# A change to a kernel

A Trainium2 kernel in raw Bass. Each change is traced through the code before it is run; then its result is given, and at the end why.

## The inputs

The reference program's inputs, by name, type and shape:

~~~text
L0_attn_x: float32 [1, 2048, 128]
L0_attn_W_in_o: float32 [128, 512]
L0_attn_b_in_o: float32 [512]
L0_attn_W_out_o: float32 [256, 128]
L0_attn_b_out_o: float32 [128]
L0_attn_W_in_i: float32 [256, 512]
L0_attn_conv_w: float32 [256, 4]
L0_attn_conv_b: float32 [256]
L0_attn_W_xp: float32 [256, 160]
L0_attn_W_dt: float32 [128, 256]
L0_attn_b_dt: float32 [256]
L0_attn_A_log: float32 [256, 16]
L0_attn_D_skip: float32 [256]
L0_attn_W_out_i: float32 [256, 256]
L0_ffn_ln1_w: float32 [128]
L0_ffn_ln1_b: float32 [128]
L0_ffn_q_w: float32 [128, 128]
L0_ffn_q_b: float32 [128]
L0_ffn_k_w: float32 [128, 128]
L0_ffn_k_b: float32 [128]
L0_ffn_v_w: float32 [128, 128]
L0_ffn_v_b: float32 [128]
L0_ffn_o_w: float32 [128, 128]
L0_ffn_o_b: float32 [128]
L0_ffn_ln2_w: float32 [128]
L0_ffn_ln2_b: float32 [128]
L0_ffn_router_w: float32 [128, 16]
L0_ffn_fc1_w: float32 [16, 128, 512]
L0_ffn_fc1_b: float32 [16, 512]
L0_ffn_fc2_w: float32 [16, 512, 128]
L0_ffn_fc2_b: float32 [16, 128]
L1_attn_Wq: float32 [128, 128]
L1_attn_Wk: float32 [128, 128]
L1_attn_Wv: float32 [128, 128]
L1_attn_Wo: float32 [128, 128]
L1_ffn_router_w: float32 [8, 128]
L1_ffn_experts_bias: float32 [8]
L1_ffn_w1: float32 [8, 128, 256]
L1_ffn_w3: float32 [8, 128, 256]
L1_ffn_w2: float32 [8, 256, 128]
L1_ffn_sw1: float32 [1, 128, 256]
L1_ffn_sw3: float32 [1, 128, 256]
L1_ffn_sw2: float32 [1, 256, 128]
~~~

## The kernel

This version passes the check below. Parts that the changes do not touch are left out, as marked.

~~~python
from contextlib import ExitStack
import concourse.bass as bass
from concourse import mybir
ALU = mybir.AluOpType
ACT = mybir.ActivationFunctionType
AX = mybir.AxisListType
F32 = mybir.dt.float32
BF16 = mybir.dt.bfloat16
I32 = mybir.dt.int32
P = 128
T = 2048
D = 128
NT = T // P
CW = 512
NC = T // CW
DI = 256
NM = DI // P
NS = 16
HALF = T // 2
EPS = 1e-5
NEG = -3.0e38
NH = 16
HD = D // NH
SCORE_SCALE = HD ** -0.5
ROWS = 9 * HD
# ... lines 26 to 28 left out
def ds(i, n):
    return bass.ds(i * n, n)
def program(nc, a, out):
    with ExitStack() as ctx:
        ctx.enter_context(nc.allow_non_contiguous_dma(reason="small per-channel vectors"))
        def sb(name, shape, dt=F32):
            return ctx.enter_context(nc.sbuf_tensor(name, shape, dt))
        def sem(name):
            return ctx.enter_context(nc.semaphore(name))
        arena = sb("arena", [P, 18, T])
        extra = sb("extra", [P, 4112])
        psum_a = ctx.enter_context(nc.psum_tensor("psum_a", [P, T], F32))
        psum_b = ctx.enter_context(nc.psum_tensor("psum_b", [P, T], F32))
        psum_ab = [psum_a, psum_b]
        def slot(i):
            return arena[:, i, :]
        def pair(i):
            return arena[:, i:i + 2, :]
        def tiled(ap):
            return ap.rearrange("p (t d) -> p t d", d=D)
        ident = sb("ident", [P, P])
        ident_bf = sb("ident_bf", [P, P], BF16)
        ones_row = sb("ones_row", [1, P])
        ones_bf = sb("ones_bf", [P, P], BF16)
        tri_bf = sb("tri_bf", [P, P], BF16)
# ... lines 54 to 60 stand in the diff
        w_dt = sb("w_dt", [P, DI])
        w_out_i = sb("w_out_i", [P, NM, DI])
        w_out_o = sb("w_out_o", [P, NM, D])
        vec = sb("vec", [P, 64])
        b_in, conv_b, b_dt, d_skip = vec[:, 0:4], vec[:, 4:6], vec[:, 6:8], vec[:, 8:10]
        conv_w = vec[:, 16:24].rearrange("p (m k) -> p m k", m=NM)
        q_b, k_b, q_b_scaled = vec[:, 24:25], vec[:, 25:26], vec[:, 26:27]
        a_neg = sb("a_neg", [P, NM, NS])
        rows = sb("rows", [P, 7, D])
        b_out_row, ln1_w, ln1_b, v_b_row, o_b_row, ln2_w, ln2_b = (rows[:, i, :] for i in range(7))
        w_att = [sb(f"w_att{i}", [P, 4, D]) for i in range(2)]
        w_raw = sb("w_raw", [P, 4, D])
        stats = sb("stats", [P, NT, 6])
        meanvar = sb("meanvar", [P, NT, 2])
        spread = sb("spread", [P, NT])
        carry = sb("carry", [P, NM, NS])
# ... lines 77 to 80 left out
        consts_ready = sem("consts_ready")
# ... lines 82 to 88 left out
        def normed(name):
            return NC * (NORMS.index(name) + 1)
# ... lines 91 to 96 left out
        def read_turned(e, xT, filled, read):
            for c in range(NC):
                e.wait_ge(filled, c + 1)
                e.activation(xT[:, c * CW:(c + 1) * CW], psum_a[:, c * CW:(c + 1) * CW], ACT.Copy).then_inc(read, 1)
# ... lines 101 to 113 left out
        def norm_dve(e, name, src, dst, affine=None):
            n = NORMS.index(name)
            with e.Fori(0, NC) as c:
                for k in range(4):
                    e.bn_stats(stats[:, bass.ds(4 * c + k, 1), :].rearrange("p a b -> p (a b)"),
                               src[:, ds(4 * c + k, D)]).then_inc(tile_stats, 1)
# ... lines 120 to 125 left out
            e.reciprocal(spread[:, :], spread[:, :]).then_inc(rstd_ready, 1)
            e.wait_ge(rstd_ready, n + 1)
            for c in range(NC):
                for t in range(4 * c, 4 * c + 4):
                    i = e.tensor_scalar(dst[:, t * D:(t + 1) * D], src[:, t * D:(t + 1) * D], meanvar[:, t:t + 1, 0],
                                        spread[:, t:t + 1], ALU.subtract, ALU.mult)
                if affine is not None:
                    chunk = tiled(dst)[:, 4 * c:4 * c + 4, :]
                    for row, op in zip(affine, (ALU.mult, ALU.add)):
                        dve_link(e, i)
                        i = e.tensor_tensor(chunk, chunk, row.unsqueeze(1).to_broadcast([P, 4, D]), op)
                i.then_inc(tile_normed, 1)
            e.wait_ge(tile_normed, normed(name))
        def norm_act(e, name):
            e.wait_ge(var_ready, NORMS.index(name) + 1)
            e.activation(spread[:, :], spread[:, :], ACT.Sqrt).then_inc(std_ready, 1)
        x_tok = slot(0)
        xn, xT = slot(1), slot(2)
        x_proj = [slot(3), slot(4)]
        gate_out = [slot(5), slot(6)]
        xm = extra[:, 0:2 * 2056].rearrange("p (m n) -> p m n", m=NM)
        conv = [slot(7), slot(8)]
        xc = pair(9)
        gate_in = pair(11)
        dtT = slot(3)
        bc32 = arena[0:32, 4, :]
        bc_parts = arena[0:96, 16, :].bitcast(BF16)[:, 0:T]
        delta = pair(7)
        sp_z, sp_w, sp_l = slot(13), slot(14), slot(15)
        du = pair(13)
        dA = [arena[:, 2 + b, :].rearrange("p (m n) -> p m n", m=NM) for b in range(2)]
        dBu = [arena[:, i, :].rearrange("p (m n) -> p m n", m=NM) for i in (4, 1)]
        c_copy = extra[:, 0:HALF]
        hs = arena[:, 15, :].rearrange("p (m n) -> p m n", m=NM)
        hc = arena[:, 17, :].rearrange("p (m n) -> p m n", m=NM)
        out_i = pair(7)
        x1 = slot(1)
# ... lines 163 to 182 left out
        def mamba_loads(e):
            e.dma_start(tiled(x_tok), a["L0_attn_x"].rearrange("b (t p) d -> p (b t) d", p=P)).then_inc(x_loaded, 16)
# ... lines 185 to 202 left out
        def row_of(v):
            return v.rearrange("(a n) -> a n", a=1).to_broadcast([P, v.shape[0]])
        def constants_pool(e):
            for i, (m, v) in enumerate([(ident[:, :], 0.0), (ident_bf[:, :], 0.0), (mask_q[:, :], 0.0),
                                        (tri_bf[:, :], 1.0), (mask_k[:, :], 0.0), (select[:, :, :], 0.0),
                                        (sum_groups[:, :], 0.0), (ones_bf[:, :], 1.0), (ones_row[:, :], 1.0)]):
                e.memset(m, v).then_inc(consts_zeroed, 1)
            e.wait_ge(consts_zeroed, 9)
            for m in (ident, ident_bf):
                e.affine_select(out=m[:, :], in_=m[:, :], compare_op=ALU.not_equal, fill=1.0, base=0,
                                pattern=[[-1, P]], channel_multiplier=1).then_inc(consts_ready, 1)
            e.affine_select(out=mask_q[:, :], in_=mask_q[:, :], compare_op=ALU.is_ge, fill=NEG, base=0,
                            pattern=[[-1, P]], channel_multiplier=1).then_inc(consts_ready, 1)
            e.affine_select(out=tri_bf[:, :], in_=tri_bf[:, :], compare_op=ALU.is_ge, fill=0.0, base=0,
                            pattern=[[1, P]], channel_multiplier=-1).then_inc(consts_ready, 1)
            e.affine_select(out=mask_k[:, :], in_=mask_k[:, :], compare_op=ALU.is_ge, fill=NEG, base=P - CW,
                            pattern=[[1, CW]], channel_multiplier=-1).then_inc(consts_ready, 1)
            for g in range(3):
                e.wait_ge(consts_ready, 5 + g)
                e.affine_select(out=select[32 * g:32 * g + 32, :, :], in_=select[32 * g:32 * g + 32, :, :],
                                compare_op=ALU.not_equal, fill=1.0, base=0,
                                pattern=[[-1, 2 * NS], [0, P]], channel_multiplier=1).then_inc(consts_ready, 1)
            for g in range(4):
# ... lines 226 to 232 stand in the diff
            e.memset(xm[:, :, 0:3], 0.0).then_inc(xm_padded, 1)
            e.wait_ge(mamba_weights_loaded, 16 * MAMBA_LOADS)
            e.wait_ge(tile_normed, normed("ln_a"))
            e.tensor_tensor(tiled(x_tok), tiled(x_tok), b_out_row.unsqueeze(1).to_broadcast([P, NT, D]), ALU.add).then_inc(x_scaled, 1)
            def state(step, first=False):
# ... lines 238 to 241 left out
                e.tensor_tensor(hc[:, 0, :], hs[:, 0, :], c_copy, ALU.mult).then_inc(hc0_done, 1)
            state(0, first=True)
            with e.Fori(1, 2 * NS) as step:
                state(step)
        def mamba_pe(e):
            e.wait_ge(consts_ready, CONSTS)
# ... lines 248 to 252 left out
            def transposes(ps):
                for t in range(NT):
                    i = e.transpose(ps[:, t * P:(t + 1) * P], xn[:, t * P:(t + 1) * P], ident[:, :])
                return i
            def product(lhs, rhs, m=P):
                def emit(ps):
                    for c in range(NC):
                        for k in range(len(lhs)):
                            i = e.matmul(ps[0:m, c * CW:(c + 1) * CW], lhs[k], rhs[k][:, c * CW:(c + 1) * CW],
# ... lines 262 to 280 left out
            for h in range(2):
# ... lines 282 to 284 left out
                def spread_row(r, dst, done):
                    for c in range(2):
                        i = e.matmul(dst[:, c * CW:(c + 1) * CW], select[:, bass.ds(r, 1), :].rearrange("p a b -> p (a b)"),
# ... lines 288 to 302 left out
                def state(n, first=False, ahead=True):
# ... lines 304 to 307 left out
                    if ahead:
# ... lines 309 to 315 left out
                with e.Fori(1, NS - 2) as n:
                    state(n)
                state(NS - 2, ahead=False)
                for m in range(NM):
                    add_y(m, h * NS + NS - 1, False, True)
            def out_tokens(ps):
                for t in range(NT):
                    for k in range(NM):
                        i = e.matmul(ps[:, t * P:(t + 1) * P], out_i[:, k, t * P:(t + 1) * P], w_out_o[:, k, :],
# ... lines 325 to 331 left out
        def mamba_act(e):
# ... lines 333 to 335 left out
            def read(n, dst, func, bias=None, m=P):
                e.wait_ge(piece_filled, n + 1)
                if bias is None:
# ... lines 339 to 341 left out
            read(0, xT, ACT.Copy)
# ... lines 343 to 346 left out
            for m in range(NM):
                read(5 + m, xm[:, m, 3:3 + T], ACT.Copy)
# ... lines 349 to 353 left out
            read(9, dtT, ACT.Copy)
            read(10, bc32, ACT.Copy, m=32)
# ... lines 356 to 367 left out
            def decay(h, n, b, first=False):
                if not first:
                    e.wait_ge(scan_done, 2 * (h * NS + n) - 2)
                for m in range(NM):
                    e.activation(dA[b][:, m, :], delta[:, m, h * HALF:(h + 1) * HALF], ACT.Exp,
                                 scale=a_neg[:, m, bass.ds(n, 1)]).then_inc(dA_ready, 1)
            def copy_c(step, first=False):
# ... lines 375 to 377 left out
                e.activation(c_copy, psum_a[:, HALF:T], ACT.Copy).then_inc(c_copied, 1)
            for h in range(2):
# ... lines 380 to 382 left out
                with e.Fori(1, NS // 2) as i:
# ... lines 384 to 388 left out
        def mamba_dve(e):
# ... lines 390 to 392 left out
            e.tensor_scalar(a_neg[:, :, :], a_neg[:, :, :], -1.0, None, ALU.mult).then_inc(a_ready, 1)
            e.wait_ge(xm_padded, 1)
            e.wait_ge(mamba_weights_loaded, 16 * MAMBA_LOADS)
            for m in range(NM):
                e.wait_ge(piece_freed, 6 + m)
                dve_link(e, e.tensor_scalar(conv[m], xm[:, m, 0:T], conv_w[:, m, 0:1], conv_b[:, m:m + 1], ALU.mult, ALU.add))
                for k in range(1, 4):
                    i = e.scalar_tensor_tensor(conv[m], xm[:, m, k:k + T], conv_w[:, m, k:k + 1], conv[m], ALU.mult, ALU.add)
# ... lines 401 to 421 left out
            e.tensor_tensor(du, delta, xc, ALU.mult).then_inc(du_ready, 1)
            e.wait_ge(du_ready, 1)
            for h in range(2):
                cols = slice(h * HALF, (h + 1) * HALF)
                def weighted_input(n, b):
                    e.wait_ge(b_spread, h * NS + n + 1)
                    e.tensor_tensor(dBu[b], du[:, :, cols], psum_a[:, 0:HALF].unsqueeze(1).to_broadcast([P, NM, HALF]),
                                    ALU.mult).then_inc(dBu_done, 1)
                def state(n, b, first=False, last=False):
# ... lines 431 to 435 left out
                    for m in range(NM):
                        e.wait_ge(dA_ready, 2 * step + m + 1)
                        start = 0.0 if h == 0 else carry[:, m, bass.ds(n, 1)]
                        e.tensor_tensor_scan(hs[:, m, :], dA[b][:, m, :], dBu[b][:, m, :], start, ALU.mult, ALU.add).then_inc(scan_done, 1)
                    if not last:
                        weighted_input(n + 1, 1 - b)
                    e.wait_ge(scan_done, 2 * step + 2)
                    if h == 0:
                        e.tensor_copy(carry[:, :, bass.ds(n, 1)], hs[:, :, HALF - 1:HALF])
# ... lines 445 to 447 left out
                    e.tensor_tensor(hc[:, 1, :], hs[:, 1, :], psum_a[:, HALF:T], ALU.mult).then_inc(hc1_done, 1)
# ... lines 449 to 451 left out
                with e.Fori(1, NS // 2 - 1) as i:
# ... lines 453 to 455 left out
                state(NS - 1, 1, last=True)
                e.wait_ge(y_added, (h + 1) * 2 * NS)
                for m in range(NM):
                    i = e.scalar_tensor_tensor(hs[:, m, :], xc[:, m, cols], d_skip[:, m:m + 1],
                                               psum_b[:, m * HALF:(m + 1) * HALF], ALU.mult, ALU.add)
                    dve_link(e, i)
                e.tensor_tensor(gate_in[:, :, cols], hs, gate_in[:, :, cols], ALU.mult).then_inc(yg_ready, 1)
                e.wait_ge(yg_ready, h + 1)
            for m in range(NM):
                e.wait_ge(piece_filled, 14 + m)
                e.tensor_tensor(out_i[:, m, :], psum_ab[(13 + m) % 2][:, :], gate_out[m], ALU.mult).then_inc(piece_freed, 1)
# ... lines 467 to 471 left out
        GROUPS = []
# ... lines 473 to 479 left out
                           (c, [(4 * c + 2, 2 * P, 0, P), (4 * c + 3, P, 2 * P, P)])]
        NG = len(GROUPS)
        NP = NG // 2
        LAST = [max(g for g in range(NG) if GROUPS[g][0] == c) for c in range(NC)]
        FIRST = [min(g for g in range(NG) if GROUPS[g][0] == c) for c in range(NC)]
# ... lines 485 to 491 stand in the diff
            queue += [("max", n, 2) for n in range(AHEAD_MAX)] if early else []
            if maxima:
                queue.insert(min(found + 3, len(queue)), ("maxrow", 0, 1))
            for t in range(NG):
# ... lines 496 to 535 stand in the diff
            s = Attention()
            s.xT_filled = sem(f"att{L}_xT_filled")
            s.xT_read = sem(f"att{L}_xT_read")
            s.qkv_filled = sem(f"att{L}_qkv_filled")
            s.qkv_read = sem(f"att{L}_qkv_read")
            s.qk_split = sem(f"att{L}_qk_split")
            s.parts_stored = sem(f"att{L}_parts_stored")
            s.ring_filled = sem(f"att{L}_ring_filled")
            s.ring_freed = sem(f"att{L}_ring_freed")
            s.scores_filled = sem(f"att{L}_scores_filled")
            s.exp_done = sem(f"att{L}_exp_done")
            s.context_done = sem(f"att{L}_context_done")
            s.context_read = sem(f"att{L}_context_read")
            s.maxrow_split = sem(f"att{L}_maxrow_split")
            s.maxrow_turned = sem(f"att{L}_maxrow_turned")
            s.value_staged = sem(f"att{L}_value_staged")
            s.staging_set = sem(f"att{L}_staging_set")
# ... lines 553 to 559 left out
            s.recip_ready = sem(f"att{L}_recip_ready")
            s.maxrow_stored = sem(f"att{L}_maxrow_stored")
            s.m_loaded = [sem(f"att{L}_m_loaded{b}") for b in range(2)]
            s.e_loaded = [sem(f"att{L}_e_loaded{b}") for b in range(2)]
            s.maxrow_loaded = [sem(f"att{L}_maxrow_loaded{b}") for b in range(2)]
            s.q_dram = nc.dram_tensor(f"q_parts{L}", [NH, 3, HD, T], BF16).ap()
            s.k_dram = nc.dram_tensor(f"k_parts{L}", [NH, 5, HD, T], BF16).ap()
            s.m_dram = nc.dram_tensor(f"max_rows{L}", [2, 3 * QT, P], BF16).ap()
            s.xn, s.xT = x_in, slot(3)
            s.q_parts = arena[:, 4:6, :].rearrange("p a n -> p (a n)").bitcast(BF16).rearrange("p (i n) -> p i n", i=4)
            s.k_parts = arena[:, 6:8, :].rearrange("p a n -> p (a n)").bitcast(BF16).rearrange("p (i n) -> p i n", i=4)
            s.full, s.rest = [slot(8), slot(16)], slot(9)
            s.v = slot(10)
            s.ctx, s.ctxT = slot(11), slot(3)
# ... lines 574 to 586 stand in the diff
            s.norm = norm
            return s
# ... lines 589 to 594 stand in the diff
                e.dma_start(s.q_dram[:, i, :, :],
                            s.q_parts[:, i, :]).then_inc(s.parts_stored, 16)
            e.wait_ge(s.qk_split, 2)
            for i in range(5):
                e.dma_start(s.k_dram[:, i, :, :], s.k_parts[:, i % 3, :]).then_inc(s.parts_stored, 16)
            e.wait_ge(s.parts_stored, 8 * 16)
            e.wait_ge(s.ones_set, 1)
            def load(q, k, h, b, done):
                for r in range(3):
                    e.dma_start(q[24 * r:24 * r + 24, b, :],
                                s.q_dram[bass.ds(h, 1), :, :, :].rearrange("a i d t -> (a i d) t")).then_inc(done, 16)
                    e.dma_start(k[24 * r:24 * r + 24, b, :],
                                s.k_dram[bass.ds(h, 1), r:r + 3, :, :].rearrange("a i d t -> (a i d) t")).then_inc(done, 16)
            def maxrow(h, b):
# ... lines 609 to 611 left out
                e.dma_start(s.eq[ROWS:ROWS + 3, b, :], s.m_dram[b, :, :].rearrange("(i t) p -> i (t p)", i=3)).then_inc(s.maxrow_loaded[b], 16)
            def step(h, b, load_max=True):
                e.wait_ge(s.context_done, NP * h + 2)
                load(s.eq, s.ek, h + 1, 1 - b, s.e_loaded[1 - b])
                maxrow(h + 1, 1 - b)
                if load_max:
                    load(s.mq, s.mk, h + 3, 1 - b, s.m_loaded[1 - b])
            load(s.mq, s.mk, 0, 0, s.m_loaded[0])
            load(s.mq, s.mk, 1, 1, s.m_loaded[1])
            load(s.eq, s.ek, 0, 0, s.e_loaded[0])
            maxrow(0, 0)
            load(s.mq, s.mk, 2, 0, s.m_loaded[0])
            with e.Fori(0, NH // 2 - 2) as i:
                step(2 * i, 0)
                step(2 * i + 1, 1)
            for h in range(NH - 4, NH - 1):
                step(h, h % 2, load_max=h + 3 < NH)
        def att_pool(e, s):
# ... lines 630 to 640 stand in the diff
            stage(0, 0)
            stage(1, 1)
            with e.Fori(1, NH // 2) as i:
                later(2 * i, 0)
                later(2 * i + 1, 1)
        def att_pe(e, s):
            if s.wt_raw is not None:
# ... lines 648 to 664 left out
            e.sem_inc(s.ring_filled, AHEAD)
            e.sem_inc(s.context_done, 2)
            def ring_wait(at):
                e.wait_ge(s.ring_freed, at - NB + 1)
            def ring_piece(h, b, n, x):
                ps, kind, k = ring(n), x[0], x[1]
                if kind == "max":
                    i, c = MAX_PIECES[k]
                    width = min(CW, (i + 1) * P - c * CW)
                    diagonal = c == i // 4
                    m = e.matmul(ps[:, 0:width], s.mq[0:ROWS, b, i * P:(i + 1) * P], s.mk[0:ROWS, b, c * CW:c * CW + width],
                                 start=True, stop=not diagonal)
                    if diagonal:
                        m = e.matmul(ps[:, width - P:width], ident_bf[:, :], mask_q[:, :], start=False, stop=True)
                else:
                    e.wait_ge(s.maxrow_split, h + 1)
                    m = e.transpose(ps[:, 0:64].bitcast(BF16), s.mparts[:, :], ident_bf[:, :])
                m.then_inc(s.ring_filled, 1)
            def scores_group(h, b, g):
                c, blocks = GROUPS[g]
                e.wait_ge(s.exp_done, NG * h + g + 1)
                for j, width, at, masked in blocks:
                    ps = psum_a[:, (g % 2) * HALF + at:(g % 2) * HALF + at + width]
                    m = e.matmul(ps, s.ek[0:ROWS + 3, b, j * P:(j + 1) * P], s.eq[0:ROWS + 3, b, (c + 1) * CW - width:(c + 1) * CW],
                                 start=True, stop=not masked)
                    if masked:
                        m = e.matmul(ps[:, 0:masked], ident_bf[:, :], mask_k[:, CW - masked:CW], start=False, stop=True)
                m.then_inc(s.scores_filled, 1)
            def context(h, b, p):
                c = GROUPS[2 * p][0]
                e.wait_ge(s.exp_done, NG * h + 2 * p + 4)
                if 2 * p == FIRST[c]:
                    e.wait_ge(s.context_read, NC * h + c + 1)
                for g in (2 * p, 2 * p + 1):
                    for j, width, at, masked in GROUPS[g][1]:
                        k = j % 4
# ... lines 701 to 720 stand in the diff
                            e.wait_ge(s.value_staged, h + 1)
# ... lines 722 to 750 stand in the diff
            e.wait_ge(s.ctx_read, 1)
            for t in range(NT):
                i = e.matmul(psum_b[:, t * P:(t + 1) * P], s.ctxT[:, t * P:(t + 1) * P], s.w[:, 3, :], start=True, stop=True)
            i.then_inc(s.out_filled, 1)
        def att_act(e, s):
            if s.wt_raw is not None:
                e.wait_ge(s.weights_turned, 1)
                e.activation(s.w[:, :, :].rearrange("p a n -> p (a n)"), psum_b[:, 0:4 * P], ACT.Copy).then_inc(s.weights_read, 1)
            read_turned(e, s.xT, s.xT_filled, s.xT_read)
            for n, (scale, bias) in enumerate(((SCORE_SCALE, q_b_scaled), (1.0, k_b))):
# ... lines 761 to 763 left out
                else:
                    e.activation(s.full[n], psum_ab[1 - n][:, :], ACT.Copy, scale=scale).then_inc(s.qkv_read, 1)
            if s.L == 1:
                e.wait_ge(s.qkv_filled, 3)
                e.activation(s.v, psum_b[:, :], ACT.Copy).then_inc(s.qkv_read, 1)
# ... lines 769 to 797 stand in the diff
            for n, parts in enumerate((s.q_parts, s.k_parts)):
                e.wait_ge(s.qkv_read, n + 1)
                dve_link(e, e.tensor_copy(parts[:, 0, :], s.full[n]))
                dve_link(e, e.tensor_tensor(s.rest, s.full[n], parts[:, 0, :], ALU.subtract))
                dve_link(e, e.tensor_copy(parts[:, 1, :], s.rest))
                e.tensor_tensor(parts[:, 2, :], s.rest, parts[:, 1, :], ALU.subtract).then_inc(s.qk_split, 1)
                e.wait_ge(s.qk_split, n + 1)
            if s.L == 0:
                e.wait_ge(s.qkv_filled, 3)
                e.tensor_tensor(tiled(s.v), tiled(psum_b[:, :]), v_b_row.unsqueeze(1).to_broadcast([P, NT, D]), ALU.add).then_inc(s.qkv_read, 1)
            e.wait_ge(s.qkv_read, 3)
            dve_link(e, e.memset(s.mpart, NEG))
            dve_link(e, e.memset(s.mparts, 0.0))
            e.sem_inc(s.ring_freed, AHEAD)
# ... lines 812 to 819 stand in the diff
                    width = min(CW, (i + 1) * P - c * CW)
                    e.tensor_reduce(s.mpart[:, i, c:c + 1], ps[:, 0:width], AX.X, ALU.max).then_inc(s.ring_freed, 1)
                    if x[1] == len(MAX_PIECES) - 1:
                        e.wait_ge(s.ring_freed, number + 1)
                        link(h, 0, e.tensor_reduce(s.mneg, s.mpart, AX.X, ALU.max, negate=True))
                        link(h, 1, e.tensor_copy(s.mparts[:, 0:16], s.mneg))
                        link(h, 2, e.tensor_tensor(s.mrest, s.mneg, s.mparts[:, 0:16], ALU.subtract))
                        link(h, 3, e.tensor_copy(s.mparts[:, 16:32], s.mrest))
                        e.tensor_tensor(s.mparts[:, 32:48], s.mrest, s.mparts[:, 16:32], ALU.subtract).then_inc(s.maxrow_split, 1)
                elif x[0] == "maxrow":
# ... lines 830 to 852 stand in the diff
        hidden2 = slot(2)
        att0 = attention(0, slot(2), "ln_b1", w_att[0], None)
        h_biased = sem("h_biased")
        ln1_scaled = sem("ln1_scaled")
        hidden2_ready = sem("hidden2_ready")
        ATT_LOADS = 16
        def attention_loads(e):
            names = ("q", "k", "v", "o")
            for i, n in enumerate(names):
# ... lines 862 to 867 left out
        def wide(row):
            return row.unsqueeze(1).to_broadcast([P, NT, D])
        def att0_before_dve(e):
            norm_dve(e, "ln_b", x1, hidden)
            e.wait_ge(attention_weights_loaded, 16 * ATT_LOADS)
            e.tensor_scalar(q_b_scaled, q_b, SCORE_SCALE, None, ALU.mult)
            norm_dve(e, "ln_b1", hidden, att0.xn, affine=(ln1_w, ln1_b))
        def att0_before_pool(e):
            e.wait_ge(attention_weights_loaded, 16 * ATT_LOADS)
            e.wait_ge(tile_normed, normed("ln_b1"))
            e.tensor_tensor(tiled(hidden), tiled(hidden), wide(o_b_row), ALU.add).then_inc(h_biased, 1)
# ... lines 879 to 883 left out
        def top_two(e, link, logits, picks, E, expert_ids, largest, second, spare, spare2, index):
            def wide_e(v):
                return v.unsqueeze(2).to_broadcast([P, NT, E])
            source = logits
            for k, value in enumerate((largest, second)):
                link(e, e.tensor_reduce(value, source, AX.X, ALU.max))
                link(e, e.tensor_tensor(spare, source, wide_e(value), ALU.is_equal))
                link(e, e.scalar_tensor_tensor(spare, spare, -64.0, expert_ids, ALU.mult, ALU.add))
                link(e, e.tensor_reduce(index, spare, AX.X, ALU.min))
                link(e, e.tensor_scalar(index, index, 64.0, None, ALU.add))
                link(e, e.tensor_tensor(picks[k], expert_ids, wide_e(index), ALU.is_equal))
                if k == 0:
                    link(e, e.scalar_tensor_tensor(spare2, picks[0], NEG, logits, ALU.mult, ALU.add))
                    source = spare2
        xt, xtT = slot(3), slot(4)
# ... lines 899 to 907 left out
        got = [slot(9), slot(10)]
# ... lines 909 to 920 left out
        before = cut(2560, 512).rearrange("p (t s e) -> p t s e", s=2, e=E0)
        largest, second, index, total, = (cut(3072 + 16 * i, 16) for i in range(4))
# ... lines 923 to 926 left out
        zeros = sb("zeros", [P, 1024])
# ... lines 928 to 944 left out
        x2 = slot(1)
# ... lines 946 to 953 left out
        def moe0_sync(e):
# ... lines 955 to 958 left out
            def weights(x, b):
                e.dma_start(fc1[:, b, :], a["L0_ffn_fc1_w"][bass.ds(x, 1), :, :].rearrange("a d f -> (a d) f")).then_inc(fc_loaded[b], 16)
                e.dma_start(fc2[:, b, :, :], a["L0_ffn_fc2_w"][bass.ds(x, 1), :, :].rearrange("a (k p) n -> p (a k) n", p=P)).then_inc(fc_loaded[b], 16)
            def inputs(x, b):
                e.dma_start(x_exp[:, b, :, :], xin_dram[bass.ds(x * CAP, CAP), :].rearrange("(s p) d -> p s d", p=P)).then_inc(x_exp_loaded[b], 16)
            def store(x, b):
                e.wait_ge(y_exp_ready, x + 1)
                e.dma_start(eout_dram[bass.ds(x * CAP, CAP), :].rearrange("(s p) d -> p s d", p=P), y_exp[:, b, :, :]).then_inc(y_exp_stored[b], 16)
# ... lines 967 to 978 left out
            with e.Fori(0, E0 // 2 - 1) as i:
# ... lines 980 to 983 left out
        def moe0_pool(e):
# ... lines 985 to 987 left out
            e.iota(ids_int, pattern=[[0, NT], [1, E0]], base=0, channel_multiplier=0).then_inc(moe_iota, 1)
            e.iota(dump_int, pattern=[[P, NT], [T, 2]], base=DUMP, channel_multiplier=1).then_inc(moe_iota, 1)
            e.wait_ge(routed, 1)
            e.wait_ge(dram_zeroed, ZEROED)
            for t in range(NT):
                for k in range(2):
                    e.indirect_dma_start(out=xin_dram, out_offset=bass.IndirectOffsetOnAxis(ap=scatter_int[:, 2 * t + k:2 * t + k + 1], axis=0),
# ... lines 995 to 997 left out
            for t in range(NT):
                for k in range(2):
                    e.indirect_dma_start(out=got[k][:, t * D:(t + 1) * D], out_offset=None, in_=eout_dram,
                                         in_offset=bass.IndirectOffsetOnAxis(ap=gather_int[:, 2 * t + k:2 * t + k + 1], axis=0)).then_inc(gathered[t // 4], 16)
        def moe0_pe(e):
# ... lines 1003 to 1014 left out
            def up(x, pair, b, first=False):
                ps = psum_ab[b]
                e.wait_ge(x_exp_loaded[b], 16 * (pair + 1))
                for s in range(ST):
                    i = e.transpose(ps[:, s * P:(s + 1) * P], x_exp[:, b, s, :], ident[:, :])
                i.then_inc(x_exp_turned, 1)
                e.wait_ge(fc_loaded[b], 32 * (pair + 1))
                e.wait_ge(x_exp_read, x + 1)
                for k in range(KF):
                    i = e.matmul(ps[:, CW + k * CAP:CW + (k + 1) * CAP], fc1[:, b, k * P:(k + 1) * P], x_expT[:, b, :], start=True, stop=True)
                i.then_inc(h_filled, 1)
            def down(x, b):
                ps = psum_ab[b]
                e.wait_ge(h_ready, x + 1)
                for s in range(ST):
                    o = ps[:, 3 * CW + s * P:3 * CW + (s + 1) * P]
                    e.matmul(o, ones_row[:, :], fc2_b[:, ds(x, D)], start=True, stop=False)
# ... lines 1032 to 1034 left out
            with e.Fori(0, E0 // 2) as i:
# ... lines 1036 to 1039 left out
        def moe0_act(e):
# ... lines 1041 to 1043 left out
            e.activation(fc1_b, psum_b[:, CW:CW + E0 * KF], ACT.Copy).then_inc(fc1_b_read, 1)
# ... lines 1045 to 1047 left out
            def hidden_units(x, b):
                e.wait_ge(h_filled, x + 1)
                for k in range(KF):
                    i = e.activation(h_exp[:, b, k, :], psum_ab[b][:, CW + k * CAP:CW + (k + 1) * CAP], ACT.Gelu,
                                     bias=fc1_b[:, bass.ds(x * KF + k, 1)])
                i.then_inc(h_ready, 1)
            with e.Fori(0, E0 // 2) as i:
                hidden_units(2 * i, 0)
                hidden_units(2 * i + 1, 1)
        def moe0_dve(e):
# ... lines 1058 to 1063 left out
            top_two(e, dve_link, logits, [picks[:, :, k, :] for k in range(2)], E0, expert_ids, largest, second, spare, spare2, index)
            e.tensor_copy(picks_bf, picks.rearrange("p t s e -> p (t s e)")).then_inc(picks_ready, 1)
            def wide_e(v):
                return v.unsqueeze(2).to_broadcast([P, NT, E0])
# ... lines 1068 to 1076 left out
            dve_link(e, e.tensor_tensor(place[:, :, 1, :], place[:, :, 1, :], total.unsqueeze(1).to_broadcast([P, NT, E0]), ALU.add))
            flat = [v.rearrange("p t s e -> p (t s e)") for v in (place, picks)]
            dve_link(e, e.scalar_tensor_tensor(flat[1], flat[0], CAP + 0.5, flat[1], ALU.is_lt, ALU.mult))
# ... lines 1080 to 1103 left out
            def expert(x, pair, b):
                ps = psum_ab[b]
                e.wait_ge(x_exp_turned, x + 1)
                e.tensor_copy(x_expT[:, b, :], ps[:, 0:CAP]).then_inc(x_exp_read, 1)
            def outputs(x, pair, b, first=False):
                e.wait_ge(y_filled, x + 1)
                if not first:
                    e.wait_ge(y_exp_stored[b], 16 * pair)
                e.tensor_scalar(y_exp[:, b, :, :], psum_ab[b][:, 3 * CW:3 * CW + CAP].rearrange("p (s d) -> p s d", d=D),
                                1.0 - 0.2, None, ALU.mult).then_inc(y_exp_ready, 1)
# ... lines 1114 to 1178 left out
        def moe1_pool(e):
            e.wait_ge(x3_ready, 1)
            e.iota(ids1_int, pattern=[[0, NT], [1, E1]], base=0, channel_multiplier=0).then_inc(moe1_iota, 1)
        def moe1_pe(e):
# ... lines 1183 to 1191 left out
            def gate_up(c, b, u, first):
                ps = psum_ab[c % 2]
# ... lines 1194 to 1206 left out
            def next_unit(c, b, u, first=False):
                if c == 0:
                    e.wait_ge(expert_loaded[b], 48 * (next_unit.pair + 1))
# ... lines 1210 to 1237 left out
        def moe1_act(e):
# ... lines 1239 to 1241 left out
            e.activation(router1_w, psum_b[:, CW:CW + E1], ACT.Copy).then_inc(router1_read, 1)
# ... lines 1243 to 1254 left out
        def moe1_dve(e):
# ... lines 1256 to 1274 left out
            def product(c, u, first=False):
# ... lines 1276 to 1278 left out
                e.tensor_tensor(prod[:, c % 2, :, :].rearrange("p k n -> p (k n)"), silu_g[:, c % 2, :],
                                psum_ab[c % 2][:, KH * CW:2 * KH * CW], ALU.mult).then_inc(prod_ready, 1)
# ... lines 1281 to 1301 left out
        def _(e):
# ... lines 1303 to 1309 left out
            for c in range(NC):
                e.wait_ge(unit_added, UNITS - NC + c + 1)
                e.dma_start(out.rearrange("b (t p) d -> p (b t) d", p=P)[:, 4 * c:4 * c + 4, :],
                            tiled(x3)[:, 4 * c:4 * c + 4, :]).then_inc(out_stored, 16)
# ... lines 1314 to 1377 left out
~~~

## The check

Each version is built for the chip and then run in the instruction-level simulator with its race detector on. The run must end, and the outputs must be finite and agree with the reference within bounds. A version can fail by a data race, a semaphore race, a deadlock, NaN or inf, wrong values, a read of memory that it has not written, or a refusal by the build. The simulator fills memory that was never written with NaN and refuses most reads of bytes that still belong to an earlier tile. The race detector takes semaphore waits and drains, with what follows from them, as order. Queue order serves between TensorE's matmuls and transposes, except in the row-tile case below; on another engine it does not order a compute instruction's write after an earlier compute instruction's read, whatever the distance. It also counts as data races, when nothing orders them, two engines on one PSUM bank and 32-partition quadrant, reads included; two matmuls from different row tiles of one tiling mode into one bank and quadrant; and two Pool instructions in which different Q7 cores both read or both write the same 16 partitions, the cores being counted from each operand's start partition. A wait on an engine's compute instruction covers its earlier compute instructions. Most reads of SBUF or PSUM bytes last written under another tensor's name are refused, padding included.

## Change 1, to the kernel above

~~~diff
--- before.py
+++ after.py
@@ -54,7 +54,7 @@
         mask_q = sb("mask_q", [P, P], BF16)
         mask_k = sb("mask_k", [P, CW], BF16)
         select = sb("select", [96, 2 * NS, P], BF16)
-        sum_groups = sb("sum_groups", [P, HD + 1])
+        sum_groups = sb("sum_groups", [P, 2 * (HD + 1)])
         w_in_o = sb("w_in_o", [P, 2 * DI])
         w_in_i = sb("w_in_i", [P, NM, 2 * DI])
         w_xp = sb("w_xp", [P, NM, P + 2 * NS])
@@ -226,7 +226,7 @@
                 e.wait_ge(consts_ready, 8 + g)
                 e.affine_select(out=sum_groups[32 * g:32 * g + 32, :], in_=sum_groups[32 * g:32 * g + 32, :],
                                 compare_op=ALU.not_equal, fill=1.0, base=0,
-                                pattern=[[-1, HD + 1]], channel_multiplier=1).then_inc(consts_ready, 1)
+                                pattern=[[-1, 2 * (HD + 1)]], channel_multiplier=1).then_inc(consts_ready, 1)
         CONSTS = 12
         def mamba_pool(e):
             e.wait_ge(consts_ready, CONSTS)
@@ -485,7 +485,7 @@
         MAX_PIECES = [(i, c) for i in range(QT) for c in range(i // 4 + 1)]
         NB = 3
         AHEAD_MAX = 16
-        def step_order(maxima=True, early=True, scores=True):
+        def step_order(turns, maxima=True, early=True, scores=True):
             order = []
             queue = [("max", n, 1) for n in range(AHEAD_MAX, len(MAX_PIECES))] if maxima else []
             found = len(queue)
@@ -496,40 +496,40 @@
                 g = t + 2
                 if g < NG or scores:
                     order.append(("scores", g % NG, g // NG))
-                if t < NG - 1:
-                    order += queue[0:2]
-                    del queue[0:2]
+                share = 2 if t < NG - 2 else 1 if t == NG - 2 else 0
+                order += queue[0:share]
+                del queue[0:share]
                 if t % 2:
                     order.append(("context", t // 2, 0))
                     for c in range(NC - 1):
-                        if t // 2 == LAST[c] // 2 + 1:
+                        if turns and t // 2 == LAST[c] // 2 + 1:
                             order.append(("turn", c, 0))
-            return order + queue + [("turn", NC - 1, 0)]
+            return order + queue + ([("turn", NC - 1, 0)] if turns else [])
         def ring_of(order):
-            return [x for x in order if x[0] in ("max", "maxrow", "turn")]
-        ORDER = step_order()
-        RING = ring_of(ORDER)
-        NR = len(RING)
-        assert NR % NB == 0
-        ORDERS = {NH - 2: step_order(early=False), NH - 1: step_order(maxima=False, early=False, scores=False)}
-        RINGS = {h: ring_of(ORDERS[h]) for h in ORDERS}
+            return [x for x in order if x[0] in ("max", "maxrow", "turn", "skip")]
+        ORDERS = [step_order(turns=False), step_order(turns=True)]
+        ORDERS[1] += [("skip", 0, 0)] * (-(len(ring_of(ORDERS[0])) + len(ring_of(ORDERS[1]))) % NB)
+        RINGS = [ring_of(order) for order in ORDERS]
+        PAIR = sum(len(ring) for ring in RINGS)
+        PAIRS = NH // 2
+        LAST_ORDERS = [step_order(turns=False, early=False), step_order(turns=True, maxima=False, early=False, scores=False)]
+        LAST_RINGS = [ring_of(order) for order in LAST_ORDERS]
         FIRST_RING = ([("max", n, 1) for n in range(len(MAX_PIECES))] + [("max", n, 2) for n in range(3)] + [("maxrow", 0, 1)]
                       + [("max", n, 2) for n in range(3, AHEAD_MAX)])
-        AHEAD = 2 * NR - len(FIRST_RING)
-        def first_piece(h):
-            if isinstance(h, int) and h < 0:
-                return AHEAD
-            if isinstance(h, int) and h == NH - 1:
-                return NR * NH + len(RINGS[NH - 2])
-            return (h + 2) * NR
-        def ring_order(h):
-            return RINGS.get(h, RING) if isinstance(h, int) else RING
-        def turned(h, c):
-            return first_piece(h) + ring_order(h).index(("turn", c, 0)) + 1
-        def phase(h):
-            return first_piece(h) % NB if isinstance(h, int) else 0
-        def loaded(count, pair, h, b, ahead):
-            return count * (((h + ahead) // 2 if pair is None else pair + (b + ahead) // 2) + 1)
+        AHEAD = NB + -len(FIRST_RING) % NB
+        START = AHEAD + len(FIRST_RING)
+        def is_last(pair):
+            return isinstance(pair, int) and pair == PAIRS - 1
+        def order_of(pair, b):
+            return (LAST_ORDERS if is_last(pair) else ORDERS)[b]
+        def rings_of(pair):
+            return LAST_RINGS if is_last(pair) else RINGS
+        def first_piece(pair, b):
+            return START + pair * PAIR + b * len(rings_of(pair)[0])
+        def phase(pair, b):
+            return (START + b * len(rings_of(pair)[0])) % NB
+        def turned(pair, c):
+            return first_piece(pair, 1) + rings_of(pair)[1].index(("turn", c, 0)) + 1
         class Attention:
             pass
         def attention(L, x_in, norm, w_cols, wt_raw):
@@ -574,13 +574,13 @@
             s.mq, s.mk, s.eq, s.ek = (slot(12 + i).bitcast(BF16).rearrange("p (b n) -> p b n", b=2) for i in range(4))
             s.pt = pair(16).rearrange("p a n -> p (a n)").rearrange("p (b n) -> p b n", b=4)
             s.vs = extra[:, 0:1024].rearrange("p (b t c) -> p b t c", b=2, c=32)
-            s.oe = extra[:, 1024:2048].rearrange("p (b n) -> p b n", b=2)
+            s.oe = slot(9).rearrange("p (c n) -> p c n", c=NC)
             s.mpart = extra[:, 2048:2112].rearrange("p (t c) -> p t c", c=4)
             s.mneg = extra[:, 2112:2128]
             s.mrest = extra[:, 2128:2144]
             s.mparts = extra[:, 2320:2384].bitcast(BF16)
             s.mrow = extra[0:48, 2176:2304].bitcast(BF16).rearrange("p (b n) -> p b n", b=2)
-            s.recip = extra[:, 2304:2312].rearrange("p (b t) -> p b t", b=2)
+            s.recip = extra[:, 2304:2320].rearrange("p (b t k) -> p b t k", b=2, k=2)
             s.w = w_cols
             s.wt_raw = wt_raw
             s.L = L
@@ -589,6 +589,8 @@
         def ring(n):
             return psum_b[:, (n % NB) * CW:(n % NB + 1) * CW]
         context_bank = psum_b[:, NB * CW:(NB + 1) * CW]
+        def ones_column(b):
+            return b * (HD + 1) + HD
         def att_sync(e, s):
             e.wait_ge(s.qk_split, 1)
             for i in range(3):
@@ -630,11 +632,13 @@
             e.wait_ge(s.xT_read, NC)
             e.memset(s.ek[64:ROWS + 3, :, :], 1.0).then_inc(s.ones_set, 1)
             e.wait_ge(s.ones_set, 1)
-            e.memset(s.vs[:, :, :, HD + 1:32], 0.0).then_inc(s.staging_set, 1)
-            e.memset(s.vs[:, :, :, HD:HD + 1], 1.0).then_inc(s.staging_set, 1)
+            e.memset(s.vs[:, :, :, :], 0.0).then_inc(s.staging_set, 1)
+            e.wait_ge(s.staging_set, 1)
+            for b in range(2):
+                e.memset(s.vs[:, b, :, ones_column(b):ones_column(b) + 1], 1.0).then_inc(s.staging_set, 1)
             e.wait_ge(s.qkv_read, 3)
             def stage(h, b):
-                e.tensor_copy(s.vs[:, b, :, 0:HD], tiled(s.v)[:, :, bass.ds(h * HD, HD)]).then_inc(s.value_staged, 1)
+                e.tensor_copy(s.vs[:, b, :, ones_column(b) - HD:ones_column(b)], tiled(s.v)[:, :, bass.ds(h * HD, HD)]).then_inc(s.value_staged, 1)
             def later(h, b):
                 e.wait_ge(s.context_done, NP * (h - 1) + 2)
                 stage(h, b)
@@ -701,20 +705,19 @@
                         m = e.matmul(context_bank[32 * k:32 * k + 32, CW - width:CW], s.vs[:, b, j, :], s.pt[:, g % 4, at:at + width],
                                      start=(j < 4), stop=(j >= 4 * c), skip_group_check=True)
                 m.then_inc(s.context_done, 1)
-            def turn(h, c, n):
-                e.wait_ge(s.context_read, NC * h + c + 2)
+            def turn(pair, c, n):
+                e.wait_ge(s.context_read, NC * (2 * pair + 1) + c + 2)
                 for t in range(4):
-                    m = e.matmul(ring(n)[:, 16 * t:16 * t + HD + 1], s.oe[:, c % 2, t * P:(t + 1) * P], sum_groups[:, :],
+                    m = e.matmul(ring(n)[:, 32 * t:32 * t + 2 * (HD + 1)], s.oe[:, c, t * P:(t + 1) * P], sum_groups[:, :],
                                  start=True, stop=True)
                 m.then_inc(s.ring_filled, 1)
-            def step(h, b, pair=None, order=ORDER):
-                idx = 0
-                for x in order:
-                    kind, k, ahead = x
+            def step(pair, b):
+                h, idx = 2 * pair + b, 0
+                for kind, k, ahead in order_of(pair, b):
                     if kind == "scores":
                         if ahead and k == 0:
-                            e.wait_ge(s.e_loaded[1 - b], loaded(96, pair, h, b, 1))
-                            e.wait_ge(s.maxrow_loaded[1 - b], loaded(16, pair, h, b, 1))
+                            e.wait_ge(s.e_loaded[1 - b], 96 * (pair + b + 1))
+                            e.wait_ge(s.maxrow_loaded[1 - b], 16 * (pair + b + 1))
                         scores_group(h + ahead, (b + ahead) % 2, k)
                     elif kind == "context":
                         if k == 0:
@@ -722,29 +725,31 @@
                         context(h, b, k)
                     else:
                         if kind == "max" and ahead == 2 and k == 0:
-                            e.wait_ge(s.m_loaded[b], loaded(96, pair, h, b, 2))
-                        ring_wait(first_piece(h) + idx)
-                        if kind == "turn":
-                            turn(h, k, phase(h) + idx)
+                            e.wait_ge(s.m_loaded[b], 96 * (pair + 2))
+                        ring_wait(first_piece(pair, b) + idx)
+                        if kind == "skip":
+                            e.sem_inc(s.ring_filled, 1)
+                        elif kind == "turn":
+                            turn(pair, k, phase(pair, b) + idx)
                         else:
-                            ring_piece(h + ahead, (b + ahead) % 2, phase(h) + idx, x)
+                            ring_piece(h + ahead, (b + ahead) % 2, phase(pair, b) + idx, (kind, k))
                         idx += 1
             e.wait_ge(s.m_loaded[0], 96)
-            for k, x in enumerate(FIRST_RING):
-                if x == ("max", 0, 2):
+            for n, (kind, k, ahead) in enumerate(FIRST_RING):
+                if (kind, k, ahead) == ("max", 0, 2):
                     e.wait_ge(s.m_loaded[1], 96)
-                ring_wait(AHEAD + k)
-                ring_piece(x[2] - 1, (x[2] - 1) % 2, AHEAD + k, x)
+                ring_wait(AHEAD + n)
+                ring_piece(ahead - 1, ahead - 1, AHEAD + n, (kind, k))
             e.wait_ge(s.e_loaded[0], 96)
             e.wait_ge(s.maxrow_loaded[0], 16)
             scores_group(0, 0, 0)
             scores_group(0, 0, 1)
-            with e.Fori(0, NH // 2 - 1) as i:
-                step(2 * i, 0, pair=i)
-                step(2 * i + 1, 1, pair=i)
-            step(NH - 2, 0, order=ORDERS[NH - 2])
-            step(NH - 1, 1, order=ORDERS[NH - 1])
-            e.wait_ge(s.ring_freed, first_piece(NH - 1) + NC)
+            with e.Fori(0, PAIRS - 1) as i:
+                step(i, 0)
+                step(i, 1)
+            step(PAIRS - 1, 0)
+            step(PAIRS - 1, 1)
+            e.wait_ge(s.ring_freed, turned(PAIRS - 1, NC - 1))
             for t in range(NT):
                 i = e.transpose(psum_a[:, t * P:(t + 1) * P], s.ctx[:, t * P:(t + 1) * P], ident[:, :])
             i.then_inc(s.ctx_turned, 1)
@@ -769,29 +774,28 @@
             e.wait_ge(s.qkv_read, 3)
             e.sem_inc(s.exp_done, 2)
             e.sem_inc(s.context_read, 1)
-            def read_context(h, c):
-                e.wait_ge(s.context_done, NP * h + LAST[c] // 2 + 3)
-                e.wait_ge(s.ring_filled, turned(h, c - 2) if c >= 2 else turned(h - 1, c + 2))
-                e.activation(s.oe[:, c % 2, :], context_bank, ACT.Copy).then_inc(s.context_read, 1)
+            def read_context(pair, c):
+                e.wait_ge(s.context_done, NP * (2 * pair) + LAST[c] // 2 + 3)
+                e.wait_ge(s.ring_filled, turned(pair - 1, c))
+                e.activation(s.oe[:, c, :], context_bank, ACT.Copy).then_inc(s.context_read, 1)
             def exp_group(h, g):
                 width = sum(w for _, w, _, _ in GROUPS[g][1])
                 e.wait_ge(s.scores_filled, NG * h + g + 1)
                 e.wait_ge(s.context_done, NP * h + g // 2 + 1)
                 e.activation(s.pt[:, g % 4, 0:width], psum_a[:, (g % 2) * HALF:(g % 2) * HALF + width], ACT.Exp).then_inc(s.exp_done, 1)
-            def step(h, last=False):
+            def step(pair, b, last=False):
                 for g in range(2, NG + 2):
                     if g < NG or not last:
-                        exp_group(h + g // NG, g % NG)
-                    for c in range(NC):
-                        if g == LAST[c] + 2:
-                            read_context(h, c)
+                        exp_group(2 * pair + b + g // NG, g % NG)
+                    if b == 0 and g - 2 in LAST:
+                        read_context(pair, LAST.index(g - 2))
             exp_group(0, 0)
             exp_group(0, 1)
-            with e.Fori(0, NH // 2 - 1) as i:
-                step(2 * i)
-                step(2 * i + 1)
-            step(NH - 2)
-            step(NH - 1, last=True)
+            with e.Fori(0, PAIRS - 1) as i:
+                step(i, 0)
+                step(i, 1)
+            step(PAIRS - 1, 0)
+            step(PAIRS - 1, 1, last=True)
             e.wait_ge(s.ctx_turned, 1)
             e.activation(s.ctxT, psum_a[:, :], ACT.Copy).then_inc(s.ctx_read, 1)
         def att_dve(e, s, finish):
@@ -812,8 +816,8 @@
             def link(h, k, ins):
                 ins.then_inc(s.split_step, 1)
                 e.wait_ge(s.split_step, 4 * h + k + 1)
-            def ring_read(step, b, idx, x):
-                ps, h, number = ring(phase(step) + idx), step + x[2], first_piece(step) + idx
+            def ring_read(pair, b, ps, number, x):
+                h = 2 * pair + b + x[2]
                 e.wait_ge(s.ring_filled, number + 1)
                 if x[0] == "max":
                     i, c = MAX_PIECES[x[1]]
@@ -830,23 +834,34 @@
                     e.tensor_copy(s.mrow[:, (b + 1) % 2, :], ps[0:48, 0:64].bitcast(BF16)).then_inc(s.maxrow_turned, 1)
                     e.wait_ge(s.maxrow_turned, h + 1)
                     e.sem_inc(s.ring_freed, 1)
+                elif x[0] == "skip":
+                    e.sem_inc(s.ring_freed, 1)
                 else:
                     c = x[1]
-                    got = ps[:, 0:64].rearrange("p (t k) -> p t k", k=16)
-                    e.reciprocal(s.recip[:, c % 2, :], got[:, :, HD]).then_inc(s.recip_ready, 1)
-                    e.wait_ge(s.recip_ready, NC * h + c + 1)
-                    e.tensor_tensor(tiled(s.ctx)[:, 4 * c:4 * c + 4, bass.ds(h * HD, HD)], got[:, :, 0:HD],
-                                    s.recip[:, c % 2, :].unsqueeze(2).to_broadcast([P, 4, HD]), ALU.mult).then_inc(s.ring_freed, 1)
-            def step(h, b):
-                for idx, x in enumerate(ring_order(h)):
-                    ring_read(h, b, idx, x)
-            for k, x in enumerate(FIRST_RING):
-                ring_read(-1, 1, k, x)
-            with e.Fori(0, NH // 2 - 1) as i:
-                step(2 * i, 0)
-                step(2 * i + 1, 1)
-            step(NH - 2, 0)
-            step(NH - 1, 1)
+                    got = ps[:, 0:P].rearrange("p (t k) -> p t k", k=32)[:, :, 0:2 * (HD + 1)].rearrange("p t (g j) -> p t g j", g=2)
+                    e.reciprocal(s.recip[:, c % 2, :, :], got[:, :, :, HD]).then_inc(s.recip_ready, 1)
+                    e.wait_ge(s.recip_ready, NC * pair + c + 1)
+                    e.tensor_tensor(tiled(s.ctx)[:, 4 * c:4 * c + 4, bass.ds(2 * pair * HD, 2 * HD)].rearrange("p t (g j) -> p t g j", g=2),
+                                    got[:, :, :, 0:HD], s.recip[:, c % 2, :, :].unsqueeze(3).to_broadcast([P, 4, 2, HD]),
+                                    ALU.mult).then_inc(s.ring_freed, 1)
+            def add_context(pair, c):
+                e.wait_ge(s.context_done, NP * (2 * pair + 1) + LAST[c] // 2 + 3)
+                e.tensor_tensor(s.oe[:, c, :], s.oe[:, c, :], context_bank, ALU.add).then_inc(s.context_read, 1)
+            def step(pair, b):
+                idx = 0
+                for x in order_of(pair, b):
+                    if x[0] == "context" and b == 1 and 2 * x[1] + 1 in LAST:
+                        add_context(pair, LAST.index(2 * x[1] + 1))
+                    elif x[0] in ("max", "maxrow", "turn", "skip"):
+                        ring_read(pair, b, ring(phase(pair, b) + idx), first_piece(pair, b) + idx, x)
+                        idx += 1
+            for n, x in enumerate(FIRST_RING):
+                ring_read(-1, 1, ring(AHEAD + n), AHEAD + n, x)
+            with e.Fori(0, PAIRS - 1) as i:
+                step(i, 0)
+                step(i, 1)
+            step(PAIRS - 1, 0)
+            step(PAIRS - 1, 1)
             e.wait_ge(s.out_filled, 1)
             finish(e, s)
         hidden = slot(0)
~~~

### Trace

1. The diff, hunk by hunk.
- `sum_groups` widens from 9 to 18 columns, and its `affine_select` pattern widens with it.
- `step_order` gains `turns`, and its piece shares change. `ORDERS`, `RINGS` and `LAST_ORDERS` now go by pair of heads; a "skip" piece, `PAIR`, `AHEAD`, `START`, `first_piece`, `phase` and `turned` are new or rewritten.
- `s.oe` moves to `slot(9)` with four chunks; `s.recip` grows to 16 floats.
- Pool zeroes all of `s.vs`, then sets ones at columns 8 (b=0) and 17 (b=1); `stage` writes the eight columns before these.
- PE: `turn` runs per pair and writes 18 columns at stride 32; "skip" does `e.sem_inc(s.ring_filled, 1)`.
- ACT: `read_context` runs for even heads only.
- DVE: `add_context` adds the odd head from `context_bank` into `s.oe`; the turn reader handles two heads; "skip" does `e.sem_inc(s.ring_freed, 1)`.

2. Constants. With `sum_groups` 18 wide, each 32-partition group gets 1.0 at p = j for j in 0..17. Extra space is 36 bytes per partition. `CONSTS` still counts four selects. Closed.

3. Staging. Does the zero memset of `s.vs` race the ones or the copies? `e.wait_ge(s.staging_set, 1)` stands after the zero memset, so columns 8 and 17 and the staged 0..7 and 9..16 are written after it. `later` waits `NP * (h - 1) + 2`, so with the initial 2 the contexts of head h-2 are done. PE takes `value_staged`, which covers the earlier Pool memsets. Closed by those waits.

4. Ring counts. `QT` is 16 (`s.mrow` has 48 rows for three parts), so `MAX_PIECES` has 4·(1+2+3+4) = 40 entries. The queue is 24 + 16 + 1 maxrow = 41. `ORDERS[0]` has 41 ring pieces; `ORDERS[1]` has 41 + 4 turns = 45. The sum is 86, and -86 % 3 = 1, so one skip is appended right after `("turn", 3, 0)`. `RINGS` lengths are 41 and 46, and `PAIR` = 87.
`FIRST_RING` has 40+3+1+13 = 57, so `AHEAD` = 3 and `START` = 60. Phases: b=0 gives 0; b=1 gives 101 % 3 = 2; the last pair's b=1 gives 85 % 3 = 1, and 60+609+25 = 694 is also 1 mod 3. PE and DVE agree.

5. Loads. `e_loaded[1 - b]` waits 96·(pair+b+1): b=0 needs head 2p+1, load p+1 of buffer 1; b=1 needs head 2p+2, load p+2 of buffer 0. `m_loaded[b]` waits 96·(pair+2) for head 2(p+1)+b. Both match the loads in `att_sync`.

6. Context bank. `LAST` comes out as 1, 5, 11, 19; part of `GROUPS` is left out. PE starts chunk c of head h on `context_read` ≥ 4h+c+1. ACT supplies four increments for the even head and DVE four for the odd one, after an initial 1. Can the two engines' increments cross? DVE's add waits `context_done` of the odd head, whose context waited for ACT's reads; ACT's next read waits for a context that waited for DVE's adds. They are serialised, and the bank is never touched by two engines at once. Closed.

7. `s.oe`. ACT overwrites chunk c on `ring_filled` ≥ `turned(pair - 1, c)`. For pair 0 that is 60-87+41+idx+1 = 15+idx, at most 59, reached by 60 after `FIRST_RING`. DVE's add follows ACT's copy through `context_read`, PE and `context_done`. `s.rest` shares `slot(9)`, but its last DVE use precedes `qk_split`, the stores and the loads. Closed for the printed users.

8. Turn reader. `got` views four blocks of 32, the 18 written columns split as 2×9; column 8 of each is the sum. The product has three free dims and one PSUM input, and the PSUM page permits one. `recip[c % 2]` is rewritten two turns later; the wait on `recip_ready` for the turn between covers the earlier product. Closed. `s.recip` at 2304:2320 ends where `s.mparts` starts.

9. Deadlock. At `add_context(p, 0)` DVE waits for the odd head's context 0. PE before that emits pieces whose slots DVE has already freed in the same order. At the end PE emits context 9, four leftover maxima, turn 3, skip; DVE adds chunk 3, then reads those. No cycle appears.

10. The skip on PE, pair 0. `first_piece(0, 1)` = 101. Turn 3 is index 44, number 145; the skip is number 146. The turn's last matmul does `m.then_inc(s.ring_filled, 1)`, taking the count from 145 to 146. DVE reads that turn after `e.wait_ge(s.ring_filled, number + 1)`, that is 146.
The skip first does `ring_wait(146)`: `ring_freed` ≥ 144, so pieces through 143 are freed. Turn 145 is not among them. Then comes `e.sem_inc(s.ring_filled, 1)`. Is the turn's matmul complete by then? The Trainium skill (PSUM, engine vs sequencer instructions) says that a sequencer-only semaphore op waits for earlier instructions to be dispatched, not completed, so its increment can fire with the matmul still in flight. No wait or drain stands between the two.
So `ring_filled` can reach 146 by the skip's increment while the turn's matmuls are running. DVE's wait for 146 can be met by either increment, and it would then read the bank that PE is writing.

11. Other waiters on the same count. ACT's `turned(0, 3)` = 101+44+1 = 146 guards the overwrite of `s.oe[:, 3, :]`; it too can be met by the skip.

12. The skip on DVE. Turn 145's product does `.then_inc(ring_freed, 1)`; the skip waits `ring_filled` ≥ 147 and then `e.sem_inc(s.ring_freed, 1)`. `ring_filled` says nothing about the product's completion. PE's piece 148 waits `ring_freed` ≥ 146, which the skip's increment can supply while the product still reads bank 145 % 3 = 1, the bank of 148. By contrast the maxrow branch puts `e.wait_ge(s.maxrow_turned, h + 1)` before its bare `e.sem_inc`.

13. Weighing. Arithmetic, layout and ordering of the pairing hold. The skip's bare increments share semaphores with the unfinished turn on both PE and DVE, and this recurs in each of the seven looped pairs. The values would often be right in practice, but the ambiguity is present on every schedule. The forecast is a semaphore race at the turn and skip ending pair 0, with the PSUM data race as its consequence.

Verdict before the run: it fails with a semaphore race (chance of passing: 13 in 100).

### Result

The version failed with a semaphore race.

~~~text
SemaphoreRace: PE (I-6426) increments semaphore 145:att0_ring_filled from 146 to 147 and is not ordered after DVE (I-3499)'s wait for it >= 145, which can be met by PE (I-6412) (incremented it to 145) and also by this update: on hardware the wait may pass after either.
~~~

## Why change 1 failed

Another version passed the same check. Against the failing version:

~~~diff
--- before.py
+++ after.py
@@ -728,6 +728,7 @@
                             e.wait_ge(s.m_loaded[b], 96 * (pair + 2))
                         ring_wait(first_piece(pair, b) + idx)
                         if kind == "skip":
+                            e.wait_ge(s.ring_filled, first_piece(pair, b) + idx)
                             e.sem_inc(s.ring_filled, 1)
                         elif kind == "turn":
                             turn(pair, k, phase(pair, b) + idx)
@@ -835,6 +836,7 @@
                     e.wait_ge(s.maxrow_turned, h + 1)
                     e.sem_inc(s.ring_freed, 1)
                 elif x[0] == "skip":
+                    e.wait_ge(s.ring_freed, number)
                     e.sem_inc(s.ring_freed, 1)
                 else:
                     c = x[1]
~~~

The message fits the first pair's skip. `first_piece(0, 1)` is 101, so turn 3 is number 145 and the skip is 146, whose `e.sem_inc(s.ring_filled, 1)` takes the count from 146 to 147. The DVE wait for 145 is likely that for number 144, the last leftover max piece. Before its increment the skip waits only `ring_freed` ≥ 144, that is, pieces through 143 freed. So neither the matmuls of 144 and 145 nor DVE's wait for 145 need be over, and the skip's increment can supply the 145th count.

The deciding rule is the Trainium skill's on PSUM: a sequencer-only semaphore op waits for dispatch, not completion.

The PE hunk's `e.wait_ge(s.ring_filled, first_piece(pair, b) + idx)` makes the count 146 first, so both matmuls are complete: a cure. The DVE hunk's wait on `ring_freed` does the same for the turn's product. The kernel before the change had no skip; each printed `ring_filled` increment in the loop rode on a matmul or transpose.

By that page a chip is exposed too: DVE may read a bank that PE is writing, a PSUM collision (not run).

The trace in hindsight. Step 10 decided it: the skip's bare increment on `ring_filled`, with the turn still in flight. It stopped at number 145 and the wait for 146; the message names the wait for 145, number 144, which is equally uncovered because `ring_wait(146)` reaches only 143.

Step 10's "No wait or drain stands between the two" is false: `ring_wait(146)` stands between, and covers pieces through 143 only.

Step 11's claim that ACT's wait "too can be met by the skip" is false: `read_context(1, 3)` first waits for `context_done` of head 2, whose context matmuls come after the turn and the skip on PE, so the turn is complete before ACT reaches that wait.

Step 12's second fault, the bare increment of `ring_freed`, is not in the message; the passing version waits there as well. The closed steps on layout, `context_bank` and loads agree with that version's pass. Step 6 rested in part on left-out `GROUPS` lines.

To carry over. When a filler step increments by a bare `sem_inc` a semaphore that engine instructions also increment, check that this increment is ordered after each wait that does not count it, or after the increments which that wait counts, on every engine that has such a filler; a wait on the issuing engine for that semaphore to reach the filler's own number is one way.
